# A change to a kernel

A Trainium2 kernel in raw Bass. Each change is traced through the code before it is run; then its result is given, and at the end why.

## The inputs

From the reference program:

~~~python
kernel_name = 'mk_prb_d1_jaxref_r4_178328'
_drawn_inputs = setup_inputs
def setup_inputs(seed: int=0):
    np.random.seed(seed)
    _w = jnp.asarray
    def _L0_attn_setup():
        import jax, jax.numpy as jnp
        import numpy as np
        B, T, C = (64, 64, 256)
        N_HEAD, HEAD_SIZE, KV_RANK = (16, 64, 128)
        BLOCK_SIZE = 64
        key = jax.random.key(seed)
        ks = jax.random.split(key, 5)
        HD = N_HEAD * HEAD_SIZE
        def init(k, shape):
            fan_in = shape[0]
            bound = 1.0 / np.sqrt(fan_in)
            return jax.random.uniform(k, shape, jnp.float32, -bound, bound)
        return {'x': jax.random.normal(ks[0], (B, T, C), jnp.float32), 'w_kv_down': init(ks[1], (C, KV_RANK)), 'w_kv_up': init(ks[2], (KV_RANK, 2 * HD)), 'w_q': init(ks[3], (C, HD)), 'w_out': init(ks[4], (HD, C))}
    _L0_attn_in = _L0_attn_setup()
    def _L0_ffn_setup():
        import jax, jax.numpy as jnp
        import numpy as np
        H = 256
        I = 128
        E = 8
        K = 2
        SI = I * 2
        B, S = (2, 256)
        def _mlp(x, gw, uw, dw):
            return jax.nn.silu(x @ gw.T) * (x @ uw.T) @ dw.T
        key = jax.random.key(seed)
        ks = jax.random.split(key, 9)
        s = 0.02
        return {'x': jax.random.normal(ks[0], (B, S, H), jnp.float32), 'gate_w': jax.random.normal(ks[1], (E, H), jnp.float32) * s, 'lb_bias': jnp.zeros((E,), jnp.float32), 'expert_gate_w': jax.random.normal(ks[2], (E, I, H), jnp.float32) * s, 'expert_up_w': jax.random.normal(ks[3], (E, I, H), jnp.float32) * s, 'expert_down_w': jax.random.normal(ks[4], (E, H, I), jnp.float32) * s, 'shared_gate_w': jax.random.normal(ks[5], (SI, H), jnp.float32) * s, 'shared_up_w': jax.random.normal(ks[6], (SI, H), jnp.float32) * s, 'shared_down_w': jax.random.normal(ks[7], (H, SI), jnp.float32) * s}
    _L0_ffn_in = _L0_ffn_setup()
    _d = {'L0_attn_x': _L0_attn_in['x'], 'L0_attn_w_kv_down': _L0_attn_in['w_kv_down'], 'L0_attn_w_kv_up': _L0_attn_in['w_kv_up'], 'L0_attn_w_q': _L0_attn_in['w_q'], 'L0_attn_w_out': _L0_attn_in['w_out'], 'L0_ffn_gate_w': _L0_ffn_in['gate_w'], 'L0_ffn_lb_bias': _L0_ffn_in['lb_bias'], 'L0_ffn_expert_gate_w': _L0_ffn_in['expert_gate_w'], 'L0_ffn_expert_up_w': _L0_ffn_in['expert_up_w'], 'L0_ffn_expert_down_w': _L0_ffn_in['expert_down_w'], 'L0_ffn_shared_gate_w': _L0_ffn_in['shared_gate_w'], 'L0_ffn_shared_up_w': _L0_ffn_in['shared_up_w'], 'L0_ffn_shared_down_w': _L0_ffn_in['shared_down_w']}
    _x0 = _d['L0_attn_x']
    _d['L0_attn_x'] = jax.random.normal(jax.random.fold_in(jax.random.key(seed), 1), (8, 512, 256), dtype=_x0.dtype)
    del _x0
    return _d
def setup_inputs(seed=0):
    import zlib
    import numpy as np
    out = dict(_drawn_inputs(seed))
    spreads = {'L0_ffn_lb_bias': (0.0, 0.8)}
    factors = {'L0_attn_w_q': 32.606,
     'L0_ffn_gate_w': 7.838,
     'L0_ffn_expert_gate_w': 6.781,
     'L0_ffn_expert_up_w': 6.696,
     'L0_ffn_expert_down_w': 6.707,
     'L0_ffn_shared_gate_w': 3.38,
     'L0_ffn_shared_up_w': 3.345,
     'L0_ffn_shared_down_w': 3.349,
     'L0_attn_w_kv_down': 4.183,
     'L0_attn_w_kv_up': 3.732,
     'L0_attn_w_out': 3.748}
    for name, (base, spread) in spreads.items():
        noise = np.random.default_rng([zlib.crc32(name.encode()), seed]).standard_normal(out[name].shape)
        drawn = base * np.exp(spread * noise) if base else spread * noise
        out[name] = jnp.asarray(drawn.astype(out[name].dtype))
    for name, factor in factors.items():
        out[name] = (out[name] * factor).astype(out[name].dtype)
    return out
~~~

## The kernel

This version passes the check below. Parts that the changes do not touch are left out, as marked.

~~~python
from contextlib import ExitStack
import concourse.bass as bass
from concourse import mybir
F32 = mybir.dt.float32
F32R = mybir.dt.float32r
BF16 = mybir.dt.bfloat16
U32 = mybir.dt.uint32
ALU = mybir.AluOpType
ACT = mybir.ActivationFunctionType
AX = mybir.AxisListType
NBATCH = 8
T = 512
C = 256
NH = 16
NE = 8
NW = NE + 2
EPS = 1e-5
MB = 512
NBLK = 23
TOKENS = NBATCH * T
NHT = NBATCH * NH
PT_AT = [0, 512, 896, 1152]
P_AT = [0, 128, 384, 768]
SPLIT_ORDER = [NE, NE + 1] + list(range(NE))
ROUTE_SUMS = 23
ROUTE_GAP = 12
ROUTE_OPS = 64
FIX_ORDER = [0, 1, 5, 2, 3, 6, 4, 7]
OWN = 5
NSEL = 16
SELECT_GAP = 5
LAG = {"exp": 2, "pt": 2, "y": 1, "yh": 2, "yl": 8, "q": 2, "k": 0, "sg": 2, "h": 0, "hh": 3, "hl": 9, "bt": 1,
       "rr": 6, "rb": 9, "max": 0}
AT = {"query": (0.3, 0.6), "key": (2.0, 2.0), "value": (1.1, 2.1), "out_part": (2.9, 0.8), "stats": -3.7,
      "scale": -2.2, "rows": -1.6, "first": 54.0, "last": 172.0, "split": -1.3, "experts": 24.0, "shared0": 18.0}
HELD = {"scores": 3, "transposes": 4, "attend": 3, "query": 4, "key": 1, "value": 2, "gate_up": 3, "out_part": 1,
        "down": 1, "recip_rows": 1, "block_rows": 4}
TAKERS = ("norm_rows", "gate_logits", "gate_columns", "latent", "query", "key", "value", "out_part", "gate_up", "down",
          "block_rows")
class Waits:
    def __init__(self, engine):
        self.engine = engine
        self.made = {}
    def wait_ge(self, sem, value):
        if value > self.made.get(id(sem), 0):
            self.made[id(sem)] = value
            self.engine.wait_ge(sem, value)
def work_order():
    ticks = [[]]
    fill, items, groups = {}, [], []
    def put(*piece):
        ticks[-1].append(piece)
    def tick(n=1):
        for _ in range(n):
            ticks.append([])
    def at(u, *piece):
        fill.setdefault(int(u // 1), []).append((u % 1, piece))
# ... lines 58 to 88 left out
    first_block, last_block = AT["first"], AT["last"]
# ... lines 90 to 101 left out
                rows = 2 * ((now - 0.5) // 2) - 1
                at(rows + 0.01, "block_rows", item[1], 0)
                at(rows + 0.02, "block_rows", item[1], 1)
            at(now, "gate_up", k, 0)
            at(now + 1, "gate_up", k, 1)
        for half_ in range(2):
            at(now + 3 + half_, "down", len(groups) - 1, half_)
        for k in range(k0, k0 + len(group)):
            at(max(now + 4.6, AT["experts"] + 18), "ring_load", k + 3)
    at(first_block - 4, "block_load", 0)
    for b in range(OWN):
        at(32 * b + 38, "store", b)
    for r, b in enumerate(FIX_ORDER):
        f = last_block + 8 + 9 * r
        for n in range(8):
            at(f + n, "rows_load", r, n)
            at(f + 4 + 0.7 * n, "combine", r, n)
        if b < OWN:
            at(f, "aside_load", r)
# ... lines 121 to 128 left out
    put("split_w", "q1")
    def place(u, end):
        for _, piece in sorted(fill.pop(u, []), key=lambda x: x[0]):
            if piece[0] == "ring_load" and piece[1] >= len(items):
                continue
            put(*piece)
            if piece[0] in TAKERS:
                tick()
            if end:
                tick(4)
        if u < 0:
            tick(3)
    for P in range(min(fill) // 4, max(fill) // 4 + 1):
        end = P > NHT // 2
# ... lines 143 to 162 left out
                if not h:
                    put("recip_rows", P)
                    tick()
            place(4 * P + 1 + 2 * h, end)
        if P >= NHT // 2 - 1:
            tick(8)
    tick(24)
    at_tick = next(i for i, t in enumerate(ticks) for p in t if p == ("routing",))
    for k in range(1, ROUTE_SUMS + 1):
        ticks[at_tick + k // 2].insert(0, ("route",))
    gap = ROUTE_SUMS + ROUTE_GAP
    ticks[at_tick + gap // 2].insert(0, ("totals",))
    for k in range(ROUTE_SUMS + 1, ROUTE_OPS + 1):
        ticks[at_tick + (k + ROUTE_GAP) // 2].append(("route",))
    end = ROUTE_OPS + ROUTE_GAP
    for i in range(NSEL):
        ticks[at_tick + end // 2 + 2 + SELECT_GAP * i].insert(0, ("select", i))
        ticks[at_tick + end // 2 + 8 + SELECT_GAP * i].append(("tokens", i))
    return ticks, items, groups
def attention_moe_kernel(nc, x, w_q, w_kvd, w_kvu, w_out, gate_w, lb_bias, w_moe, consts, out):
    ctx = ExitStack()
    with ctx:
        def sb(name, shape, dt=F32):
            return ctx.enter_context(nc.sbuf_tensor(name, shape, dt))
        def new_sem(name):
            return ctx.enter_context(nc.semaphore("s_" + name))
        wqH = sb("wqH", [128, 2, 1024], F32R)
        wqL = sb("wqL", [128, 2, 1024], F32R)
# ... lines 191 to 205 left out
        pt = sb("pt", [128, 4, 1280])
# ... lines 207 to 212 left out
        hh = sb("hh", [128, 3, 2, 512], F32R)
# ... lines 214 to 220 left out
        ones = sb("ones", [128, 128])
        st = sb("st", [128, 4, 6])
        mv = sb("mv", [128, 4, 2])
        ve = sb("ve", [128, 4])
        half = sb("half", [128, 4])
        rstd = sb("rstd", [128, 4])
        nmax = sb("nmax", [128, 4, 4])
        rs = sb("rs", [128, 4, 8])
        rr = sb("rr", [128, 4, 8])
        rrT = sb("rrT", [8, 2, 128])
        lg = sb("lg", [128, 32, 8])
        kc = sb("kc", [128, 232])
        hilo = sb("hilo", [128, 2, 64])
        ohA = sb("ohA", [128, 2, 4, 128], BF16)
        ohB = sb("ohB", [128, 2, 4, 184], BF16)
        m12 = sb("m12", [128, 64])
        m3 = sb("m3", [128, 32])
        e1 = sb("e1", [128, 8])
        wm = sb("wm", [128, 8])
        PS = [ctx.enter_context(nc.psum_tensor(f"PS{i}", [128, 512], F32)) for i in range(8)]
        xs_d = nc.dram_tensor("xs_scratch", [NBATCH, 128, 2048], F32)
        wm_d = nc.dram_tensor("wm_scratch", [NW * 128, 1536], F32)
        xn_d = nc.dram_tensor("xn_scratch", [TOKENS, C], F32)
        y_d = nc.dram_tensor("y_scratch", [NBLK * MB, C], F32)
        rr_d = nc.dram_tensor("rr_scratch", [4, 2, 4, 128], F32)
        part_d = nc.dram_tensor("part_scratch", [TOKENS, C], F32)
        d_xin = [new_sem(f"d_xin{i}") for i in range(2)]
        d_ident, d_mask, d_gw, d_lb, d_kc = (new_sem("d_" + n) for n in ("ident", "mask", "gw", "lb", "kc"))
# ... lines 249 to 253 left out
        d_tri = new_sem("d_tri")
# ... lines 255 to 265 left out
        p_xt, p_lgt, p_lgc, p_tot, p_tk, p_lat, p_q, p_k, p_v = (
            new_sem("p_" + n) for n in ("xt", "lgt", "lgc", "tot", "tk", "lat", "q", "k", "v"))
        p_S, p_T, p_rb, p_PV, p_out, p_bt, p_gu, p_dn = (
            new_sem("p_" + n) for n in ("S", "T", "rb", "PV", "out", "bt", "gu", "dn"))
        a_whi, a_xth, a_lgr, a_sig, a_lat, a_q, a_k, a_v, a_exp, a_pt, a_rb, a_yh, a_wo = (
            new_sem("a_" + n) for n in ("whi", "xth", "lgr", "sig", "lat", "q", "k", "v", "exp", "pt", "rb", "yh",
                                        "wo"))
        a_wm, a_bt, a_tanh, a_hh, a_ys = (new_sem("a_" + n) for n in ("wm", "bt", "tanh", "hh", "ys"))
        v_cst, v_wlo, v_st, v_mv, v_xn, v_xtl, v_lg, v_ro, v_tot, v_sel, v_tk, v_lat, v_q, v_k = (
            new_sem("v_" + n) for n in ("cst", "wlo", "st", "mv", "xn", "xtl", "lg", "ro", "tot", "sel", "tk", "lat", "q",
                                        "k"))
        v_max, v_pt, v_rr, v_y, v_bt, v_sg, v_h, v_add, v_fx = (
            new_sem("v_" + n) for n in ("max", "pt", "rr", "y", "bt", "sg", "h", "add", "fx"))
        g_cst, g_sel, g_ve, g_rstd, g_wm, g_wo, g_yl, g_hl = (
            new_sem("g_" + n) for n in ("cst", "sel", "ve", "rstd", "wm", "wo", "yl", "hl"))
        block = ctx.enter_context(nc.Block())
        ticks, items, groups = work_order()
        def walk():
            for i in range(len(ticks)):
                for lag in range(12, -1, -1):
                    if i >= lag:
                        for piece in ticks[i - lag]:
                            yield (lag, piece[0]) + tuple(piece[1:]) + (0,) * (3 - len(piece))
        added = {}
# ... lines 290 to 303 left out
        def last_add(b):
            return max(fixed[b, 0], fixed[b, 1])
        def split_done(i):
            q = SPLIT_ORDER.index(i)
            return d_wmd[q % 2], 16 * (q // 2 + 1)
        def down_done(k):
            return 2 * group_of[k] + 2
# ... lines 311 to 332 left out
        for at_tick, t in enumerate(ticks):
# ... lines 334 to 347 left out
        def bank(*piece):
            return bank_of[piece]
        def released(*piece):
            before = before_of[piece]
            if not before:
                return g_cst, 1
            return released_by[before[0]](*before[1:])
        wr_all = wr[:, :, :, :].rearrange("p s a n -> p (s a n)")
        hh_all = hh[:, :, :, :].rearrange("p s a n -> p (s a n)")
        xr_w = xr[:, :, :].rearrange("p a n -> p (a n)")[:, 0:768]
        raw_w = {
            "d": (rb[:, 0:256], w_kvd, wdH[:, :, :].rearrange("p c n -> p (c n)"), wdL[:, :, :].rearrange("p c n -> p (c n)")),
            "q0": (pp[:, 0, 0:1024], w_q[:, 0:1024], wqH[:, 0, :], wqL[:, 0, :]),
            "q1": (pp[:, 1, 0:1024], w_q[:, 1024:2048], wqH[:, 1, :], wqL[:, 1, :]),
            "k": (acc[:, 0, :, :].rearrange("p t n -> p (t n)"), w_kvu[:, 0:1024], wkH[:, :], wkL[:, :]),
            "v": (xr[:, :, :].rearrange("p a n -> p (a n)"), w_kvu[:, 1024:2048], wvH[:, :], wvL[:, :]),
        }
        rank, j512, below, jc, pcol, iota = (kc[:, i:j] for i, j in ((0, 8), (8, 16), (16, 80), (80, 103), (103, 104),
                                                                     (104, 232)))
        m1, m2 = m12[:, 0:32], m12[:, 32:64]
        hi, lo = hilo[:, 0, :], hilo[:, 1, :]
        lgf = lg[:, :, :].rearrange("p t e -> p (t e)")
        slot_of = lgf[:, 0:64].bitcast(U32)
        coef = lgf[:, 64:128]
        row_of = lgf[:, 128:151].bitcast(U32)
        token_of = lgf[:, 151:151 + 4 * NBLK].bitcast(U32)
        acc_flat = acc[:, :, :, :].rearrange("p b t n -> p (b t n)")
        sums = acc_flat[:, 2048:2048 + 184]
        ROUTE = ["s", "w", "c0", "c1", "A", "tot", "pos", "tri"]
        yr = xg[:, :, :, :].rearrange("p a c n -> p (a c n)").bitcast(F32)
        def rv(name, n=256):
            i = 1024 + 256 * ROUTE.index(name)
            return acc_flat[:, i:i + n]
        def rv3(name):
            return rv(name).rearrange("p (t e) -> p t e", e=8)
        def wr_flat(i):
            return wr_all[:, 2048 * i:2048 * i + 2048]
        def x_in(b):
            return acc[:, 1 + b % 2, :, :]
        def xT_part(b, c):
            if b < 1:
                return xs[:, 0, c, :], xs[:, 1, c, :]
            w = wr_flat(b % 2)
            return w[:, c * 512:c * 512 + 512], w[:, 1024 + c * 512:1536 + c * 512]
        def xs_ready(b):
            return (v_xtl, 2) if b < 1 else (d_xs, 16 * b)
        def scaled(b):
            return v_xn, 4 * b + 4
        def out_w(c):
            s = slice(c * 1024, c * 1024 + 1024)
            return (w_out[:, s],) + tuple(a[:, :, :].rearrange("p c n -> p (c n)")[:, s] for a in (woH, woL))
        def rows128(d):
            return d.rearrange("(t p) c -> p t c", p=128)
        def tile2(g):
            return g[:, :].rearrange("p (t n) -> p t n", t=2)
        def S_tiles(j):
            return (0, 1) if j == 0 else (j + 1,)
        def exps(n, t):
            P, h = divmod(n, 2)
            return 8 * P + (1 + 2 * h, 2 + 2 * h, 5 + h, 7 + h)[t]
        def pt_evictor(i, j):
            n = sum((a + b) % 2 == (i + j) % 2 for a in range(i + 1) for b in range(3 if a < i else j + 1))
            return (i + j) % 2 == 0, n
        def pt_done(i, j):
            on_scalar, n = pt_evictor(i, j)
            return (a_pt if on_scalar else v_pt), n
        def pt_part(i, j):
            at, n = ((0, 512), (512, 384), (896, 384))[j]
            return pt[:, i % 4, at:at + n]
        def hh_free(k):
            if k >= 3:
                return ((p_dn, down_done(k - 3)),)
            return tuple((sem, 16 if k < 2 else 16 * (NW // 2)) for sem in d_wmd)
        def f32(a):
            return a.bitcast(F32)
        def sync_program(e):
            w = Waits(e)
            e.dma_start(x_in(0), rows128(x[0])).then_inc(d_xin[0], 16)
            e.dma_start(ident[:, :], consts[:, 0:128]).then_inc(d_ident, 16)
            e.dma_start(hf[:, 0, 0:384], consts[:, 0:384]).then_inc(d_mask, 16)
            e.dma_start(hf[0:64, 1, 0:384], consts[64:128, 0:384]).then_inc(d_mask, 16)
            e.dma_start(hf[64:128, 1, 0:384], consts[0:64, 0:384]).then_inc(d_mask, 16)
            e.dma_start(gw[:, :, :], gate_w).then_inc(d_gw, 16)
            e.dma_start(lb[:, :], lb_bias).then_inc(d_lb, 16)
            e.dma_start(kc[:, :], consts[:, 384:616]).then_inc(d_kc, 16)
            for name in ("d", "q0", "q1", "k", "v"):
                if name == "q0":
                    w.wait_ge(d_xin[0], 16)
                e.dma_start(raw_w[name][0], raw_w[name][1]).then_inc(d_wraw[name], 16)
            e.dma_start(x_in(1), rows128(x[1])).then_inc(d_xin[1], 16)
            def moe_load(q):
                if q:
                    w.wait_ge(g_wm, q)
                else:
                    w.wait_ge(v_wlo, whi_at["v"])
                e.dma_start(xr_w, w_moe[SPLIT_ORDER[q]]).then_inc(d_wmraw, 16)
            for lag, kind, i, j in walk():
# ... lines 445 to 457 left out
                    w.wait_ge(p_q, 8 * i)
                    w.wait_ge(p_lat, i)
                    w.wait_ge(p_lgt, 1)
                    e.dma_start(f32(xs[:, :, :, :].rearrange("p a c n -> p (a c n)")), xs_d[i]).then_inc(d_xs, 16)
                elif kind == "routing" and lag == 0:
                    w.wait_ge(v_lg, NBATCH)
                    w.wait_ge(p_xt, 2 * NBATCH)
                    for b in (NBATCH - 2, NBATCH - 1):
                        w.wait_ge(d_xn[b % 2], 16 * (b // 2 + 1))
                    e.dma_start(rv("tri", 128), consts[:, 616:744]).then_inc(d_tri, 16)
                elif kind == "split_moe" and lag == 0 and i == 0:
                    moe_load(0)
                elif kind == "split_moe" and lag == 8:
                    s = i % 2
                    r = SPLIT_ORDER[i] * 128
                    w.wait_ge(g_wm, i + 1)
                    e.dma_start(wm_d[r:r + 128, :], f32(hh_all[:, 1536 * s:1536 * s + 1536])).then_inc(d_wmd[s], 16)
                    if i + 1 < NW:
                        moe_load(i + 1)
# ... lines 477 to 489 left out
                elif kind == "acc_load" and lag == 0:
                    if i >= 2:
                        w.wait_ge(d_store[i % 2], 16 * (i // 2))
                    elif i:
                        w.wait_ge(v_ro, ROUTE_OPS)
                    else:
                        w.wait_ge(g_wo, 2)
                    e.dma_start(acc[:, i % 2, :, :], rows128(x[i])).then_inc(d_acc[i % 2], 16)
                elif kind == "ring_load" and lag == 0 and items[i][0] == "s":
# ... lines 499 to 517 left out
                elif kind == "aside_load" and lag == 0:
# ... lines 519 to 522 left out
                    else:
                        w.wait_ge(d_y[0], 16 * NBLK)
                        w.wait_ge(d_y[1], 16 * NBLK)
                    e.dma_start(acc[:, 2, :, :], rows128(part_d[b * T:b * T + T, :])).then_inc(d_aside, 16)
                elif kind == "out_store" and lag == 0:
# ... lines 528 to 543 left out
        def tensor_program(e):
            w = Waits(e)
            def three(o, pairs, first=True, last=True):
                for i, (aH, aL, bH, bL) in enumerate(pairs):
                    e.matmul(o, aH, bH, start=first and i == 0, stop=False)
                    e.matmul(o, aH, bL, start=False, stop=False)
                    done = e.matmul(o, aL, bH, start=False, stop=last and i == len(pairs) - 1)
                return done
            for lag, kind, i, j in walk():
# ... lines 553 to 624 left out
                elif kind == "value":
# ... lines 626 to 630 left out
                    for n in range(2):
                        t = slice((2 * j + n) * 128, (2 * j + n) * 128 + 128)
                        done = three(g[:, n * 256:n * 256 + 256], [(lat[:, 0, t], lat[:, 1, t], wvH[:, s], wvL[:, s])])
                    done.then_inc(p_v, 1)
                elif kind == "latent":
                    w.wait_ge(*xs_ready(i))
# ... lines 637 to 640 left out
                elif kind == "out_part":
                    b, g4 = divmod(i, 4)
                    w.wait_ge(g_yl, 2 * i + 2)
                    w.wait_ge(g_wo, 2)
                    w.wait_ge(*free)
                    for n in range(2):
                        t = slice((2 * j + n) * 128, (2 * j + n) * 128 + 128)
                        done = three(g[:, 256 * n:256 * n + 256],
                                     [(yy[:, p, 0, t], yy[:, p, 1, t], woH[:, 2 * g4 + p, :], woL[:, 2 * g4 + p, :])
                                      for p in range(2)])
                    done.then_inc(p_out, 1)
                elif kind == "norm_rows":
                    w.wait_ge(*scaled(i))
                    w.wait_ge(d_ident, 16)
                    w.wait_ge(*free)
                    for t in range(4):
                        done = e.transpose(g[:, t * 128:t * 128 + 128], x_in(i)[:, t, j * 128:j * 128 + 128], ident[:, :])
                    done.then_inc(p_xt, 1)
                elif kind == "gate_logits":
                    w.wait_ge(v_xtl, 2 * i + 2)
# ... lines 661 to 663 left out
                elif kind == "gate_columns":
                    w.wait_ge(a_lgr, i + 1)
                    w.wait_ge(*free)
                    for t in range(4):
                        done = e.transpose(g[:, 8 * t:8 * t + 8], hf[0:8, 1, 128 * t:128 * t + 128], ident[0:8, 0:8])
                    done.then_inc(p_lgc, 1)
                elif kind == "totals":
                    g, g2 = bank("totals", 0, 0), bank("totals", 1, 0)
                    w.wait_ge(v_ro, ROUTE_SUMS)
                    w.wait_ge(g_cst, 1)
                    w.wait_ge(d_tri, 16)
                    w.wait_ge(*released("totals", 0, 0))
                    w.wait_ge(*released("totals", 1, 0))
                    e.matmul(g[:, 0:256], ones[:, :], rv("A"), start=True, stop=True)
                    e.matmul(g[:, 256:512], rv("tri", 128), rv("A"), start=True, stop=True).then_inc(p_tot, 1)
                    e.matmul(g2[:, 0:8], ones[:, :], e1[:, :], start=True, stop=True).then_inc(p_tot, 1)
                elif kind == "tokens":
                    w.wait_ge(v_sel, 5 * i + 5)
                    w.wait_ge(g_sel, i + 1)
                    w.wait_ge(*free)
                    for c in range(4):
                        done = e.matmul(g[:, 0:184], ohA[:, i % 2, c, :], ohB[:, i % 2, c, :], start=c == 0, stop=c == 3)
                    done.then_inc(p_tk, 1)
                elif kind == "block_rows":
                    w.wait_ge(d_xr, 64 * i + 64)
                    w.wait_ge(*free)
                    for t in range(4):
                        done = e.transpose(g[:, t * 128:t * 128 + 128], xr[:, t, j * 128:j * 128 + 128], ident[:, :])
                    done.then_inc(p_bt, 1)
                elif kind == "gate_up":
                    item = items[i]
# ... lines 695 to 706 left out
                elif kind == "down":
                    k0, n_items = groups[i]
                    w.wait_ge(g_hl, k0 + n_items)
                    w.wait_ge(*free)
                    for n in range(2):
                        t = slice((2 * j + n) * 128, (2 * j + n) * 128 + 128)
                        done = three(g[:, 256 * n:256 * n + 256],
                                     [(hh[:, k % 3, 0, t], hh[:, k % 3, 1, t], wr[:, k % 3, 0, 512:768],
                                       wr[:, k % 3, 1, 512:768]) for k in range(k0, k0 + n_items)])
                    done.then_inc(p_dn, 1)
        def scalar_program(e):
            w = Waits(e)
            def copy(o, i):
                return e.activation(o, i, ACT.Copy)
            for lag, kind, i, j in walk():
# ... lines 722 to 746 left out
                elif kind == "routing" and lag == 0:
                    w.wait_ge(v_lg, NBATCH)
                    w.wait_ge(p_xt, 2 * NBATCH)
                    for b in (NBATCH - 2, NBATCH - 1):
                        w.wait_ge(d_xn[b % 2], 16 * (b // 2 + 1))
                    e.activation(rv("s"), lgf, ACT.Exp, scale=-1.0).then_inc(a_sig, 1)
                elif kind == "latent" and lag == 0:
                    w.wait_ge(p_lat, i + 1)
# ... lines 755 to 831 left out
        def route_ops(e, w):
            count = [0]
            def own():
                if count[0]:
                    w.wait_ge(v_ro, count[0])
                count[0] += 1
            def tt(o, a, b, op):
                own()
                e.tensor_tensor(o, a, b, op).then_inc(v_ro, 1)
            def ts(o, a, s1, s2, op1, op2=None):
                own()
                if op2 is None:
                    e.tensor_scalar(o, a, s1, None, op1).then_inc(v_ro, 1)
                else:
                    e.tensor_scalar(o, a, s1, s2, op1, op2).then_inc(v_ro, 1)
            def reduce(o, a, op):
                own()
                e.tensor_reduce(o, a, AX.X, op).then_inc(v_ro, 1)
            def recip(o):
                own()
                e.reciprocal(o, o).then_inc(v_ro, 1)
            def cp(o, a):
                own()
                e.tensor_copy(o, a).then_inc(v_ro, 1)
            def bm(m):
                return m.unsqueeze(2).to_broadcast([128, 32, 8])
            def bt(m):
                return m.unsqueeze(1).to_broadcast([128, 32, 8])
# ... lines 860 to 969 left out
            own()
            e.tensor_scalar(be, be, pcol, None, ALU.add).then_inc(v_ro, 1)
            yield
            cp(row_of, be)
            assert count[0] == ROUTE_OPS, count[0]
            yield
        def vector_program(e):
            w = Waits(e)
            route = route_ops(e, w)
            def low(o, a, hi):
                return e.tensor_tensor(o, a, f32(hi), ALU.subtract)
            adds = fixed_parts = 0
# ... lines 982 to 988 left out
            for lag, kind, i, j in walk():
                if kind == "norm_stats" and lag == 0:
# ... lines 991 to 996 left out
                    if i:
                        w.wait_ge(*scaled(i - 1))
                        w.wait_ge(g_ve, i)
                    for t in range(4):
                        w.wait_ge(v_st, 4 * i + t + 1)
                        e.bn_aggr(mv[:, t, :], st[:, t, :]).then_inc(v_mv, 1)
                elif kind == "norm_scale" and lag == 0:
                    a = x_in(i)
                    w.wait_ge(g_rstd, i + 1)
                    for t in range(4):
                        e.tensor_scalar(a[:, t, :], a[:, t, :], mv[:, t, 0:1], rstd[:, t:t + 1], ALU.subtract,
                                        ALU.mult).then_inc(v_xn, 1)
                elif kind == "split_w" and lag == 0:
                    raw, _, oH, oL = raw_w[i]
# ... lines 1011 to 1016 left out
                elif kind == "gate_columns" and lag == 0:
                    w.wait_ge(p_lgc, i + 1)
                    w.wait_ge(d_lb, 16)
                    e.tensor_tensor(lg[:, 4 * i:4 * i + 4, :],
                                    bank(kind, i, j)[:, 0:32].rearrange("p (t e) -> p t e", e=8),
                                    lb[:, :].unsqueeze(1).to_broadcast([128, 4, 8]), ALU.add).then_inc(v_lg, 1)
                elif kind == "route" and lag == 0:
                    next(route)
                elif kind == "totals" and lag == 0:
                    g, g2 = bank("totals", 0, 0), bank("totals", 1, 0)
                    w.wait_ge(v_ro, ROUTE_SUMS)
                    w.wait_ge(p_tot, 1)
                    e.tensor_copy(rv("tot"), g[:, 0:256]).then_inc(v_tot, 1)
                    e.tensor_copy(rv("s"), g[:, 0:256]).then_inc(v_tot, 1)
                    e.tensor_copy(rv("pos"), g[:, 256:512]).then_inc(v_tot, 1)
                    w.wait_ge(p_tot, 2)
                    e.tensor_copy(wm[:, :], g2[:, 0:8]).then_inc(v_tot, 1)
                elif kind == "select" and lag == 0:
                    w.wait_ge(v_ro, ROUTE_OPS)
                    if i >= 2:
                        w.wait_ge(p_tk, i - 1)
                    e.tensor_tensor(ohA[:, i % 2, :, :], iota.unsqueeze(1).to_broadcast([128, 4, 128]),
                                    lo[:, 4 * i:4 * i + 4].unsqueeze(2).to_broadcast([128, 4, 128]),
                                    ALU.is_equal).then_inc(v_sel, 1)
                    for n in range(4 * i, 4 * i + 4):
                        e.tensor_scalar(ohB[:, i % 2, n % 4, 0:92], iota[:, 0:4 * NBLK], hi[:, n:n + 1], pcol, ALU.is_equal,
                                        ALU.mult).then_inc(v_sel, 1)
                elif kind == "tokens" and lag == 1:
                    w.wait_ge(p_tk, i + 1)
                    w.wait_ge(v_tk, i)
                    if i:
                        e.tensor_tensor(sums, bank(kind, i, j)[:, 0:184], sums, ALU.add).then_inc(v_tk, 1)
                    else:
                        w.wait_ge(v_ro, ROUTE_OPS)
                        e.tensor_copy(sums, bank(kind, i, j)[:, 0:184]).then_inc(v_tk, 1)
                    if i == NSEL - 1:
                        w.wait_ge(v_tk, NSEL)
                        e.scalar_tensor_tensor(token_of, sums[:, 92:184], 128.0, sums[:, 0:92], ALU.mult,
                                               ALU.add).then_inc(v_tk, 1)
                elif kind == "latent" and lag == 1:
                    w.wait_ge(a_lat, i + 1)
                    low(lat[:, 1, :], bank(kind, i, j)[:, :], lat[:, 0, :]).then_inc(v_lat, 1)
                elif kind == "query" and lag == LAG["q"]:
                    w.wait_ge(a_q, i + 1)
                    low(qk[:, i % 2, 1, 1, :], bank(kind, i, j)[:, :], qk[:, i % 2, 0, 1, :]).then_inc(v_q, 1)
                elif kind == "key" and lag == LAG["k"]:
                    w.wait_ge(a_k, i + 1)
                    e.scalar_tensor_tensor(qk[:, i % 2, 1, 0, :], bank(kind, i, j)[:, :], 0.125, f32(qk[:, i % 2, 0, 0, :]),
                                           ALU.mult, ALU.subtract).then_inc(v_k, 1)
                elif kind == "scores" and lag == LAG["max"]:
                    for h in range(2):
# ... lines 1068 to 1086 left out
                elif kind == "attend" and lag == LAG["y"]:
                    w.wait_ge(p_PV, i + 1)
                    w.wait_ge(d_rb, 32 * i + 32)
                    if i:
                        w.wait_ge(g_yl, i)
                    e.tensor_tensor(yf[:, :], bank(kind, i, j)[:, :], rb[:, :], ALU.mult).then_inc(v_y, 1)
                elif kind == "out_part" and lag == 0:
                    b = i // 4
# ... lines 1095 to 1098 left out
                    if b >= OWN:
                        w.wait_ge(v_fx, fixed_parts)
                    e.tensor_tensor(a, a, tile2(bank(kind, i, j)), ALU.add).then_inc(v_add, 1)
                    adds = added[kind, i, j]
                elif kind == "down" and lag == 0 and items[groups[i][0]][0] == "s":
# ... lines 1104 to 1108 left out
                    if b >= OWN:
                        w.wait_ge(v_fx, fixed_parts)
                    e.tensor_tensor(a, a, tile2(bank(kind, i, j)), ALU.add).then_inc(v_add, 1)
                    adds = added[kind, i, j]
                elif kind == "block_rows" and lag == LAG["bt"]:
                    w.wait_ge(a_bt, 2 * i + j + 1)
                    low(xg[:, 1, j, :], bank(kind, i, j)[:, :], xg[:, 0, j, :]).then_inc(v_bt, 1)
                elif kind == "gate_up" and lag == LAG["sg"] and j == 0:
                    t = hf[:, i % 2, :]
                    w.wait_ge(a_tanh, i + 1)
                    e.scalar_tensor_tensor(t, t, 1.0, bank(kind, i, j)[:, :], ALU.add, ALU.mult).then_inc(v_sg, 1)
                elif kind == "gate_up" and lag == LAG["h"] and j == 1:
                    t = hf[:, i % 2, :]
                    w.wait_ge(p_gu, 2 * i + 2)
                    w.wait_ge(v_sg, i + 1)
                    e.scalar_tensor_tensor(t, t, 0.5, bank(kind, i, j)[:, :], ALU.mult, ALU.mult).then_inc(v_h, 1)
                elif kind == "combine" and lag == 0:
                    b = FIX_ORDER[i]
# ... lines 1127 to 1137 left out
                    e.scalar_tensor_tensor(a, yr[:, 256 * j:256 * j + 256], coef[:, col:col + 1], a, ALU.mult,
                                           ALU.add).then_inc(v_fx, 1)
                    fixed_parts = 8 * i + j + 1
        def gpsimd_program(e):
            w = Waits(e)
            e.memset(ones[:, :], 1.0).then_inc(g_cst, 1)
            e.memset(half[:, :], -0.5).then_inc(g_cst, 1)
            for lag, kind, i, j in walk():
                if kind == "norm_stats" and lag == 0:
                    w.wait_ge(v_mv, 4 * i + 4)
                    if i:
                        w.wait_ge(g_rstd, i)
                    e.tensor_scalar(ve[:, :], mv[:, :, 1], EPS, None, ALU.add).then_inc(g_ve, 1)
                    w.wait_ge(g_ve, i + 1)
                    w.wait_ge(g_cst, 2)
                    if i:
                        w.wait_ge(*scaled(i - 1))
                    e.tensor_tensor(rstd[:, :], ve[:, :], half[:, :], ALU.pow).then_inc(g_rstd, 1)
                elif kind == "w_out" and lag == 12:
                    w.wait_ge(a_wo, i + 1)
                    e.tensor_tensor(out_w(i)[2], acc[:, 0, :, :].rearrange("p t n -> p (t n)"), f32(out_w(i)[1]),
                                    ALU.subtract).then_inc(g_wo, 1)
                elif kind == "split_moe" and lag == 6:
                    s = i % 2
                    w.wait_ge(a_wm, i + 1)
                    e.tensor_tensor(hh_all[:, 1536 * s + 768:1536 * s + 1536], xr_w,
                                    f32(hh_all[:, 1536 * s:1536 * s + 768]), ALU.subtract).then_inc(g_wm, 1)
                elif kind == "select" and lag == 0:
                    w.wait_ge(v_ro, ROUTE_OPS)
                    w.wait_ge(d_kc, 16)
                    if i >= 2:
                        w.wait_ge(p_tk, i - 1)
                    for n in range(4 * i, 4 * i + 4):
                        last = e.tensor_scalar(ohB[:, i % 2, n % 4, 92:184], iota[:, 0:4 * NBLK], hi[:, n:n + 1],
                                               float(n % 32), ALU.is_equal, ALU.mult)
                    last.then_inc(g_sel, 1)
                elif kind == "ring_load" and lag == 0 and items[i][0] == "r":
                    b = items[i][1]
                    w.wait_ge(v_ro, ROUTE_OPS)
                    w.wait_ge(d_wmd[0], 16 * (NW // 2))
                    w.wait_ge(d_wmd[1], 16 * (NW // 2))
                    w.wait_ge(p_dn, down_done(i - 3))
                    e.indirect_dma_start(f32(wr_all[:, 1536 * (i % 3):1536 * (i % 3) + 1536]), None, wm_d[:, :],
                                         bass.IndirectOffsetOnAxis(row_of[:, b:b + 1], 0)).then_inc(d_ring_r[i % 3], 16)
                elif kind == "block_load" and lag in (1, 3, 5, 7) or kind == "block_rows" and j == 1 and i + 1 < NBLK and (
                        lag in (4, 6, 8, 10)):
                    b, t = (i, lag // 2) if kind == "block_load" else (i + 1, lag // 2 - 2)
                    w.wait_ge(v_tk, NSEL + 1)
                    for s in range(2):
                        w.wait_ge(d_xn[s], 16 * 4)
                    w.wait_ge(g_wm, NW)
                    if b:
                        w.wait_ge(p_bt, 2 * b)
                    n = 4 * b + t
                    e.indirect_dma_start(xr[:, t, :], None, xn_d[:, :],
                                         bass.IndirectOffsetOnAxis(token_of[:, n:n + 1], 0)).then_inc(d_xr, 16)
                elif kind == "rows_load" and lag == 0:
                    if i:
                        w.wait_ge(v_fx, 8 * (i - 1) + j + 1)
                    else:
                        w.wait_ge(p_gu, 2 * routed_item[NBLK - 1] + 2)
                        w.wait_ge(d_y[0], 16 * NBLK)
                        w.wait_ge(d_y[1], 16 * NBLK)
                    t, k = divmod(j, 2)
                    col = 32 * k + 4 * FIX_ORDER[i] + t
                    e.indirect_dma_start(yr[:, 256 * j:256 * j + 256], None, y_d[:, :],
                                         bass.IndirectOffsetOnAxis(slot_of[:, col:col + 1], 0)).then_inc(d_yr[j], 16)
                elif kind == "gate_up" and lag == LAG["hl"] and j == 1:
# ... lines 1206 to 1208 left out
                    e.tensor_tensor(hh[:, i % 3, 1, :], hf[:, i % 2, :], f32(hh[:, i % 3, 0, :]),
                                    ALU.subtract).then_inc(g_hl, 1)
                elif kind == "attend" and lag == LAG["yl"]:
                    w.wait_ge(a_yh, i + 1)
                    if i >= 2:
                        w.wait_ge(p_out, 2 * (i // 2))
                    e.tensor_tensor(yy[:, i % 2, 1, :], yf[:, :], f32(yy[:, i % 2, 0, :]), ALU.subtract).then_inc(g_yl, 1)
        @block.sync
        def _(eng):
            sync_program(eng)
        @block.scalar
        def _(eng):
            scalar_program(eng)
        @block.vector
        def _(eng):
            vector_program(eng)
        @block.gpsimd
        def _(eng):
            gpsimd_program(eng)
        @block.tensor
        def _(eng):
            tensor_program(eng)
def kernel(**inputs):
# ... lines 1232 to 1234 left out
    a = {k: np.asarray(v) for k, v in inputs.items()}
    def rows(w, n):
        return np.ascontiguousarray(w.reshape(n, 128, -1).transpose(1, 0, 2).reshape(128, -1))
    gates = np.concatenate([a["L0_ffn_expert_gate_w"], a["L0_ffn_shared_gate_w"].reshape(2, 128, C)])
    ups = np.concatenate([a["L0_ffn_expert_up_w"], a["L0_ffn_shared_up_w"].reshape(2, 128, C)])
    downs = np.concatenate([a["L0_ffn_expert_down_w"],
                            a["L0_ffn_shared_down_w"].reshape(C, 2, 128).transpose(1, 0, 2)])
    w_moe = np.concatenate(
        [w.transpose(0, 2, 1).reshape(NW, 2, 128, 128).transpose(0, 2, 1, 3).reshape(NW, 128, 256) for w in (gates, ups)]
        + [downs.transpose(0, 2, 1)], axis=2)
    consts = np.zeros((128, 744), np.float32)
    consts[:, 0:128] = np.eye(128)
    consts[:, 128:384] = np.where(np.arange(256)[None, :] > np.arange(128)[:, None], -3e38, 0.0)
    consts[:, 384:392] = 8 - np.arange(8)
    consts[:, 392:400] = MB * np.arange(8)
    consts[:, 400:464] = np.tril(np.ones((8, 8)), -1).reshape(1, 64)
    consts[:, 464:487] = np.arange(NBLK)
    consts[:, 487] = np.arange(128)
    consts[:, 488:616] = np.arange(128)
    consts[:, 616:744] = np.triu(np.ones((128, 128)), 1)
    arrays = {
        "x": a["L0_attn_x"],
        "w_q": rows(a["L0_attn_w_q"], 2),
        "w_kvd": rows(a["L0_attn_w_kv_down"], 2),
        "w_kvu": a["L0_attn_w_kv_up"],
        "w_out": rows(a["L0_attn_w_out"], 8),
        "gate_w": a["L0_ffn_gate_w"].T.reshape(2, 128, NE).transpose(1, 0, 2),
        "lb_bias": np.tile(a["L0_ffn_lb_bias"][None, :], (128, 1)),
        "w_moe": w_moe,
# ... lines 1264 to 1267 left out
    args = [nc.dram_tensor(k, v.shape, mybir.dt.from_np(v.dtype), kind="ExternalInput").ap() for k, v in arrays.items()]
    args.append(nc.dram_tensor("out_0", (NBATCH, T, C), F32, kind="ExternalOutput").ap())
# ... lines 1270 to 1273 left out
~~~

## The check

Each version is built for the chip and then run in the instruction-level simulator with its race detector on. The run must end, and the outputs must be finite and agree with the reference within bounds. A version can fail by a data race, a semaphore race, a deadlock, NaN or inf, wrong values, a read of memory that it has not written, or a refusal by the build. The simulator fills memory that was never written with NaN and refuses most reads of bytes that still belong to an earlier tile.

## Change 1, to the kernel above

~~~diff
--- before.py
+++ after.py
@@ -25,14 +25,15 @@
 ROUTE_SUMS = 23
 ROUTE_GAP = 12
 ROUTE_OPS = 64
+ROUTE_TICKS = 0.7
 FIX_ORDER = [0, 1, 5, 2, 3, 6, 4, 7]
 OWN = 5
 NSEL = 16
-SELECT_GAP = 5
-LAG = {"exp": 2, "pt": 2, "y": 1, "yh": 2, "yl": 8, "q": 2, "k": 0, "sg": 2, "h": 0, "hh": 3, "hl": 9, "bt": 1,
+SELECT_GAP = 3
+LAG = {"exp": 2, "pt": 2, "y": 1, "yh": 4, "yl": 8, "q": 2, "k": 0, "sg": 2, "h": 0, "hh": 3, "hl": 9, "bt": 1,
        "rr": 6, "rb": 9, "max": 0}
 AT = {"query": (0.3, 0.6), "key": (2.0, 2.0), "value": (1.1, 2.1), "out_part": (2.9, 0.8), "stats": -3.7,
-      "scale": -2.2, "rows": -1.6, "first": 54.0, "last": 172.0, "split": -1.3, "experts": 24.0, "shared0": 18.0}
+      "scale": -2.2, "rows": -1.6, "first": 54.0, "last": 172.0, "split": -1.3, "experts": 23.0, "shared0": 18.0}
 HELD = {"scores": 3, "transposes": 4, "attend": 3, "query": 4, "key": 1, "value": 2, "gate_up": 3, "out_part": 1,
         "down": 1, "recip_rows": 1, "block_rows": 4}
 TAKERS = ("norm_rows", "gate_logits", "gate_columns", "latent", "query", "key", "value", "out_part", "gate_up", "down",
@@ -108,7 +109,6 @@
             at(now + 3 + half_, "down", len(groups) - 1, half_)
         for k in range(k0, k0 + len(group)):
             at(max(now + 4.6, AT["experts"] + 18), "ring_load", k + 3)
-    at(first_block - 4, "block_load", 0)
     for b in range(OWN):
         at(32 * b + 38, "store", b)
     for r, b in enumerate(FIX_ORDER):
@@ -169,15 +169,16 @@
     tick(24)
     at_tick = next(i for i, t in enumerate(ticks) for p in t if p == ("routing",))
     for k in range(1, ROUTE_SUMS + 1):
-        ticks[at_tick + k // 2].insert(0, ("route",))
+        ticks[at_tick + int(k * ROUTE_TICKS)].insert(0, ("route",))
     gap = ROUTE_SUMS + ROUTE_GAP
-    ticks[at_tick + gap // 2].insert(0, ("totals",))
+    ticks[at_tick + int(gap * ROUTE_TICKS)].insert(0, ("totals",))
     for k in range(ROUTE_SUMS + 1, ROUTE_OPS + 1):
-        ticks[at_tick + (k + ROUTE_GAP) // 2].append(("route",))
-    end = ROUTE_OPS + ROUTE_GAP
+        ticks[at_tick + int((k + ROUTE_GAP) * ROUTE_TICKS)].append(("route",))
+    end = at_tick + int((ROUTE_OPS + ROUTE_GAP) * ROUTE_TICKS)
     for i in range(NSEL):
-        ticks[at_tick + end // 2 + 2 + SELECT_GAP * i].insert(0, ("select", i))
-        ticks[at_tick + end // 2 + 8 + SELECT_GAP * i].append(("tokens", i))
+        ticks[end + 2 + SELECT_GAP * i].insert(0, ("select", i))
+        ticks[end + 8 + SELECT_GAP * i].append(("tokens", i))
+    ticks[end + 10 + SELECT_GAP * (NSEL - 1)].append(("block_load", 0))
     return ticks, items, groups
 def attention_moe_kernel(nc, x, w_q, w_kvd, w_kvu, w_out, gate_w, lb_bias, w_moe, consts, out):
     ctx = ExitStack()
@@ -229,10 +230,10 @@
         rr = sb("rr", [128, 4, 8])
         rrT = sb("rrT", [8, 2, 128])
         lg = sb("lg", [128, 32, 8])
-        kc = sb("kc", [128, 232])
+        kc = sb("kc", [128, 264])
         hilo = sb("hilo", [128, 2, 64])
-        ohA = sb("ohA", [128, 2, 4, 128], BF16)
-        ohB = sb("ohB", [128, 2, 4, 184], BF16)
+        ohA0 = sb("ohA", [128, 4, 128])
+        ohB = sb("ohB", [128, 2, 4, 4 * NBLK])
         m12 = sb("m12", [128, 64])
         m3 = sb("m3", [128, 32])
         e1 = sb("e1", [128, 8])
@@ -276,8 +277,8 @@
                                         "k"))
         v_max, v_pt, v_rr, v_y, v_bt, v_sg, v_h, v_add, v_fx = (
             new_sem("v_" + n) for n in ("max", "pt", "rr", "y", "bt", "sg", "h", "add", "fx"))
-        g_cst, g_sel, g_ve, g_rstd, g_wm, g_wo, g_yl, g_hl = (
-            new_sem("g_" + n) for n in ("cst", "sel", "ve", "rstd", "wm", "wo", "yl", "hl"))
+        g_cst, g_ve, g_rstd, g_wm, g_wo, g_yl, g_hl = (
+            new_sem("g_" + n) for n in ("cst", "ve", "rstd", "wm", "wo", "yl", "hl"))
         block = ctx.enter_context(nc.Block())
         ticks, items, groups = work_order()
         def walk():
@@ -362,8 +363,8 @@
             "k": (acc[:, 0, :, :].rearrange("p t n -> p (t n)"), w_kvu[:, 0:1024], wkH[:, :], wkL[:, :]),
             "v": (xr[:, :, :].rearrange("p a n -> p (a n)"), w_kvu[:, 1024:2048], wvH[:, :], wvL[:, :]),
         }
-        rank, j512, below, jc, pcol, iota = (kc[:, i:j] for i, j in ((0, 8), (8, 16), (16, 80), (80, 103), (103, 104),
-                                                                     (104, 232)))
+        rank, j512, below, jc, pcol, iota, token = (kc[:, i:j] for i, j in (
+            (0, 8), (8, 16), (16, 80), (80, 103), (103, 104), (104, 232), (232, 264)))
         m1, m2 = m12[:, 0:32], m12[:, 32:64]
         hi, lo = hilo[:, 0, :], hilo[:, 1, :]
         lgf = lg[:, :, :].rearrange("p t e -> p (t e)")
@@ -372,7 +373,8 @@
         row_of = lgf[:, 128:151].bitcast(U32)
         token_of = lgf[:, 151:151 + 4 * NBLK].bitcast(U32)
         acc_flat = acc[:, :, :, :].rearrange("p b t n -> p (b t n)")
-        sums = acc_flat[:, 2048:2048 + 184]
+        sums = acc_flat[:, 2048:2048 + 4 * NBLK]
+        ohA = ohA0[:, :, :], acc_flat[:, 2304:2816].rearrange("p (n s) -> p n s", n=4)
         ROUTE = ["s", "w", "c0", "c1", "A", "tot", "pos", "tri"]
         yr = xg[:, :, :, :].rearrange("p a c n -> p (a c n)").bitcast(F32)
         def rv(name, n=256):
@@ -429,7 +431,7 @@
             e.dma_start(hf[64:128, 1, 0:384], consts[0:64, 0:384]).then_inc(d_mask, 16)
             e.dma_start(gw[:, :, :], gate_w).then_inc(d_gw, 16)
             e.dma_start(lb[:, :], lb_bias).then_inc(d_lb, 16)
-            e.dma_start(kc[:, :], consts[:, 384:616]).then_inc(d_kc, 16)
+            e.dma_start(kc[:, :], consts[:, 384:648]).then_inc(d_kc, 16)
             for name in ("d", "q0", "q1", "k", "v"):
                 if name == "q0":
                     w.wait_ge(d_xin[0], 16)
@@ -464,7 +466,7 @@
                     w.wait_ge(p_xt, 2 * NBATCH)
                     for b in (NBATCH - 2, NBATCH - 1):
                         w.wait_ge(d_xn[b % 2], 16 * (b // 2 + 1))
-                    e.dma_start(rv("tri", 128), consts[:, 616:744]).then_inc(d_tri, 16)
+                    e.dma_start(rv("tri", 128), consts[:, 648:776]).then_inc(d_tri, 16)
                 elif kind == "split_moe" and lag == 0 and i == 0:
                     moe_load(0)
                 elif kind == "split_moe" and lag == 8:
@@ -679,10 +681,9 @@
                     e.matmul(g2[:, 0:8], ones[:, :], e1[:, :], start=True, stop=True).then_inc(p_tot, 1)
                 elif kind == "tokens":
                     w.wait_ge(v_sel, 5 * i + 5)
-                    w.wait_ge(g_sel, i + 1)
                     w.wait_ge(*free)
                     for c in range(4):
-                        done = e.matmul(g[:, 0:184], ohA[:, i % 2, c, :], ohB[:, i % 2, c, :], start=c == 0, stop=c == 3)
+                        done = e.matmul(g[:, 0:4 * NBLK], ohA[i % 2][:, c, :], ohB[:, i % 2, c, :], start=c == 0, stop=c == 3)
                     done.then_inc(p_tk, 1)
                 elif kind == "block_rows":
                     w.wait_ge(d_xr, 64 * i + 64)
@@ -1035,24 +1036,23 @@
                     w.wait_ge(v_ro, ROUTE_OPS)
                     if i >= 2:
                         w.wait_ge(p_tk, i - 1)
-                    e.tensor_tensor(ohA[:, i % 2, :, :], iota.unsqueeze(1).to_broadcast([128, 4, 128]),
+                    e.tensor_tensor(ohA[i % 2], iota.unsqueeze(1).to_broadcast([128, 4, 128]),
                                     lo[:, 4 * i:4 * i + 4].unsqueeze(2).to_broadcast([128, 4, 128]),
                                     ALU.is_equal).then_inc(v_sel, 1)
                     for n in range(4 * i, 4 * i + 4):
-                        e.tensor_scalar(ohB[:, i % 2, n % 4, 0:92], iota[:, 0:4 * NBLK], hi[:, n:n + 1], pcol, ALU.is_equal,
-                                        ALU.mult).then_inc(v_sel, 1)
+                        e.tensor_scalar(ohB[:, i % 2, n % 4, :], iota[:, 0:4 * NBLK], hi[:, n:n + 1],
+                                        token[:, n % 32:n % 32 + 1], ALU.is_equal, ALU.mult).then_inc(v_sel, 1)
                 elif kind == "tokens" and lag == 1:
                     w.wait_ge(p_tk, i + 1)
                     w.wait_ge(v_tk, i)
                     if i:
-                        e.tensor_tensor(sums, bank(kind, i, j)[:, 0:184], sums, ALU.add).then_inc(v_tk, 1)
+                        e.tensor_tensor(sums, bank(kind, i, j)[:, 0:4 * NBLK], sums, ALU.add).then_inc(v_tk, 1)
                     else:
                         w.wait_ge(v_ro, ROUTE_OPS)
-                        e.tensor_copy(sums, bank(kind, i, j)[:, 0:184]).then_inc(v_tk, 1)
+                        e.tensor_copy(sums, bank(kind, i, j)[:, 0:4 * NBLK]).then_inc(v_tk, 1)
                     if i == NSEL - 1:
                         w.wait_ge(v_tk, NSEL)
-                        e.scalar_tensor_tensor(token_of, sums[:, 92:184], 128.0, sums[:, 0:92], ALU.mult,
-                                               ALU.add).then_inc(v_tk, 1)
+                        e.tensor_copy(token_of, sums).then_inc(v_tk, 1)
                 elif kind == "latent" and lag == 1:
                     w.wait_ge(a_lat, i + 1)
                     low(lat[:, 1, :], bank(kind, i, j)[:, :], lat[:, 0, :]).then_inc(v_lat, 1)
@@ -1162,15 +1162,6 @@
                     w.wait_ge(a_wm, i + 1)
                     e.tensor_tensor(hh_all[:, 1536 * s + 768:1536 * s + 1536], xr_w,
                                     f32(hh_all[:, 1536 * s:1536 * s + 768]), ALU.subtract).then_inc(g_wm, 1)
-                elif kind == "select" and lag == 0:
-                    w.wait_ge(v_ro, ROUTE_OPS)
-                    w.wait_ge(d_kc, 16)
-                    if i >= 2:
-                        w.wait_ge(p_tk, i - 1)
-                    for n in range(4 * i, 4 * i + 4):
-                        last = e.tensor_scalar(ohB[:, i % 2, n % 4, 92:184], iota[:, 0:4 * NBLK], hi[:, n:n + 1],
-                                               float(n % 32), ALU.is_equal, ALU.mult)
-                    last.then_inc(g_sel, 1)
                 elif kind == "ring_load" and lag == 0 and items[i][0] == "r":
                     b = items[i][1]
                     w.wait_ge(v_ro, ROUTE_OPS)
@@ -1242,7 +1233,7 @@
     w_moe = np.concatenate(
         [w.transpose(0, 2, 1).reshape(NW, 2, 128, 128).transpose(0, 2, 1, 3).reshape(NW, 128, 256) for w in (gates, ups)]
         + [downs.transpose(0, 2, 1)], axis=2)
-    consts = np.zeros((128, 744), np.float32)
+    consts = np.zeros((128, 776), np.float32)
     consts[:, 0:128] = np.eye(128)
     consts[:, 128:384] = np.where(np.arange(256)[None, :] > np.arange(128)[:, None], -3e38, 0.0)
     consts[:, 384:392] = 8 - np.arange(8)
@@ -1251,7 +1242,8 @@
     consts[:, 464:487] = np.arange(NBLK)
     consts[:, 487] = np.arange(128)
     consts[:, 488:616] = np.arange(128)
-    consts[:, 616:744] = np.triu(np.ones((128, 128)), 1)
+    consts[:, 616:648] = 128 * np.arange(32)[None, :] + np.arange(128)[:, None]
+    consts[:, 648:776] = np.triu(np.ones((128, 128)), 1)
     arrays = {
         "x": a["L0_attn_x"],
         "w_q": rows(a["L0_attn_w_q"], 2),
~~~

### Trace

1. The hunks, in diff order.
 - Constants: `ROUTE_TICKS = 0.7` added, `SELECT_GAP` 5 to 3, `LAG["yh"]` 2 to 4, `AT["experts"]` 24 to 23.
 - `work_order`: `block_load 0` leaves unit `first_block - 4`.
 - The tail of `work_order`: ticks of `route`, `totals`, `select`, `tokens`, and `block_load 0` at `end + 10 + 45`.
 - SBUF: `kc` 232 to 264 columns; `ohA` BF16 two-deep becomes `ohA0` fp32 one-deep; `ohB` becomes fp32 `[128,2,4,92]`.
 - `g_sel` removed.
 - `token = kc[:, 232:264]`; `sums` 184 to 92 columns; second `ohA` half at `acc_flat[:, 2304:2816]`.
 - DMAs of `kc` and `tri`: new `consts` columns.
 - PE `tokens`: one wait fewer, fp32 operands, 92 columns.
 - Vector `select` and `tokens`: operands, widths, final copy. GpSimd `select` removed.
 - Host `consts`: 776 columns.

2. Space. Old `ohA` is 2·4·128·2 = 2048 B; new `ohA0` is 4·128·4 = 2048 B. Old `ohB` is 2·4·184·2 = 2944 B; new is 2·4·92·4 = 2944 B. `kc` grows by 128 B. Several allocations are left out, so no total can be formed; the growth is one small row.

3. Constants. `consts[:, 384:648]` is 264 columns and fills `kc[:, 0:264]`. Host columns 616:648 land at `kc` 232:264, which is `token`. The triangle is written at 648:776 and read by `consts[:, 648:776]` into `rv("tri", 128)`. Both are 128 wide, and the earlier columns keep their places.

4. Values. The old pair summed `pcol` and `float(n % 32)` separately and formed 128·high + low. The new table holds 128·(n%32) + p. For n = 33, p = 5 both give 133. For n = 63, p = 127 both give 4095. Could precision be lost? Operands are now fp32, the one-hot factor is 0 or 1, and at most one row should match a slot. Bf16 would have rounded 4095, but neither tile is bf16 now. `e.tensor_copy(token_of, sums)` converts fp32 integers to U32, 92 columns on each side. Slots with no token stay 0, as before.

5. Legality. Stationary `ohA[i % 2][:, c, :]` is [128,128] fp32 and moving `ohB` is [128,92] fp32: the same dtype, with 368 B of output per partition in one bank. Vector `tensor_scalar` takes two pointer scalars, `hi[:, n:n+1]` and `token[:, ...]`. The Trainium skill's "Scalar operands" section asks that two [P,1] scalars in one instruction share a dtype; both are fp32. `ohB` is written in full over its 92 columns, so nothing unwritten reaches the PE.

6. Does the second `ohA` half overwrite live bytes? `rv` gives s 1024, w 1280, c0 1536, c1 1792, A 2048, tot 2304, pos 2560, tri 2816. Columns 2304:2816 are exactly `tot` and `pos`; `sums` is 2048:2140, inside A, and the triangle begins where the half ends. The printed writers of tot and pos are Vector copies in `totals`, and the PE `totals` matmuls read only A, tri, ones and e1. `select` 0 first does `w.wait_ge(v_ro, ROUTE_OPS)`, so all 64 route ops have completed before `select` 1 writes there. The bodies that read tot and pos are in left-out lines of `route_ops`, but every op there increments `v_ro`.

7. Later users of that region. `acc_load` writes `acc[:, i % 2]`, columns 0:2048 only. `aside_load` writes `acc[:, 2]`, columns 2048:3072. Its printed branch waits for `d_y` at 16·NBLK on both semaphores, so all expert blocks have been stored. Those need the gathers, which wait `v_tk` 17, which needs `p_tk` 16. Every PE read of the half is therefore complete. The other branch is left out. Earlier contents of `acc[:, 2]` as `x_in(1)` are guarded before the routing as they were.

8. Ring of two. `select` i with i >= 2 waits `p_tk` i−1, so tokens i−2 has read its half. For i = 2: `p_tk` 1, tokens 0. For i = 15: `p_tk` 14, tokens 13. On the PE, `v_sel` 5i+5 counts one `ohA` write and four `ohB` writes per select: 5 at i = 0, 80 at i = 15. GpSimd no longer writes `ohB`, so the `g_sel` wait has nothing left to protect. The removed `d_kc` wait served GpSimd's own read of `iota`. Vector already read `iota` and `pcol` from the same DMA, and `token` arrives under the same completion; its own `d_kc` wait sits in left-out lines.

9. Tick arithmetic. Route 23 is at int(16.1) = 16. `totals` is at int(24.5 or just under) = 24. Route 24 is at int(25.2) = 25. Route 64 is at int(53.2) = 53. `end` is 53 past `at_tick`, and `select` 0 is at 55. The generator is stepped 64 times, with totals strictly between 23 and 24.

10. Does the shorter gap close a cycle? `select` i+2 is at end + 2 + 3(i+2) = end + 8 + 3i, the very tick of `tokens` i. `select` is inserted first, `tokens` appended last. Vector stops at `select` i+2 on `p_tk` i+1; the PE must reach `tokens` i, which waits `v_sel` 5i+5 from `select` i, six ticks earlier. A cycle would need a PE piece up to `tokens` i, or the bank of `tokens` i, to wait, directly or through another engine, on a Vector piece that comes after `select` i+2. The printed lag-0 Vector outputs are `key`, `scores` max, `out_part`, `down`, `gate_up` j=1. `walk` runs larger lags first, so in that tick the evictions with lag >= 1 precede the select. `place` calls `tick()` after each taker, so `key` is in a tick before the `scores` placed after it, and a bank held one tick is released by an earlier tick. The `tokens` i−1 eviction is at T−2. No printed edge closes the loop; the bank allocator is left out.

11. `block_load 0` is at end + 55 = at_tick + 108, with lags 1 to 7. `tokens` 15 is at at_tick + 106 and its copy to `token_of` at 107, so GpSimd's `v_tk` 17 is met first. Previously `tokens` 15 stood at 38 + 8 + 75 = 121 past `at_tick`, and in the passing order it had to come before PE `block_rows` 0, or that wait on `d_xr` would never end. Now the last gather is at 115, still earlier. GpSimd also waits `g_wm` NW, incremented by itself at `split_moe` lag 6. If any split came after tick at_tick + 109, GpSimd would block on itself. The split positions and that of `routing` are in left-out lines of `work_order`. `AT["experts"]` moves by −1, apparently to bring them forward, and `ring_load` is bounded by `experts + 18` = 41, nine units before the old load at 50.

12. `yh` at lag 4. Vector writes `yf` at lag 1, GpSimd reads `yy` half 0 and `yf` at lag 8 after `a_yh`. The next `yf` write waits `g_yl` i. Lag 4 lies between 1 and 8, so the tick order is kept; the accesses themselves are ordered by the waits, and the scalar body is left out.

13. Weighing. Values, shapes, scalar dtypes and the two-deep ring agree. The riskiest new access is `ohA[1]` over tot and pos, closed by `w.wait_ge(v_ro, ROUTE_OPS)` in `select`. The remaining exposure is a deadlock from the moved `block_load 0` or the tighter select spacing, whose placement lines are partly unseen. The forecast is a pass.

Verdict before the run: it passes the check (chance of passing: 82 in 100).

### Result

The version passed the check. It also gave the right result on a Trainium2 chip.

## Why change 1 passed

A near version was refused by the build:

~~~text
AssertionError: tensor_tensor on nc.gpsimd: is_equal with in0 dt.float32, in1 dt.float32 and out dt.float32 has no Pool-engine datapath: with a floating-point out the Pool engine runs only pow, or add, subtract and mult on floating-point inputs (neuron-cc: NCC_IBIR766 "the Pool engine only supports pow/add/subtract/mult for float TensorTensor", or NCC_IXCG966 / NCC_IXCG083 when in0 is a 32- or 64-bit integer); use nc.vector.tensor_tensor
  line 1267, in kernel: attention_moe_kernel(nc, *args)
  line 1221, in attention_moe_kernel: @block.gpsimd
  line 1223, in _: gpsimd_program(eng)
  line 1167, in gpsimd_program: e.tensor_tensor(ohA[i % 2], iota.unsqueeze(1).to_broadcast([128, 4, 128]),
~~~

From that version to this one (the hunks that bear on the fault; 2 others are left out):

~~~diff
--- before.py
+++ after.py
@@ -277,6 +278,6 @@
         v_max, v_pt, v_rr, v_y, v_bt, v_sg, v_h, v_add, v_fx = (
             new_sem("v_" + n) for n in ("max", "pt", "rr", "y", "bt", "sg", "h", "add", "fx"))
-        g_cst, g_sel, g_ve, g_rstd, g_wm, g_wo, g_yl, g_hl = (
-            new_sem("g_" + n) for n in ("cst", "sel", "ve", "rstd", "wm", "wo", "yl", "hl"))
+        g_cst, g_ve, g_rstd, g_wm, g_wo, g_yl, g_hl = (
+            new_sem("g_" + n) for n in ("cst", "ve", "rstd", "wm", "wo", "yl", "hl"))
         block = ctx.enter_context(nc.Block())
         ticks, items, groups = work_order()
@@ -680,6 +681,5 @@
                     e.matmul(g2[:, 0:8], ones[:, :], e1[:, :], start=True, stop=True).then_inc(p_tot, 1)
                 elif kind == "tokens":
-                    w.wait_ge(v_sel, 4 * i + 4)
-                    w.wait_ge(g_sel, i + 1)
+                    w.wait_ge(v_sel, 5 * i + 5)
                     w.wait_ge(*free)
                     for c in range(4):
@@ -1037,4 +1037,7 @@
                     if i >= 2:
                         w.wait_ge(p_tk, i - 1)
+                    e.tensor_tensor(ohA[i % 2], iota.unsqueeze(1).to_broadcast([128, 4, 128]),
+                                    lo[:, 4 * i:4 * i + 4].unsqueeze(2).to_broadcast([128, 4, 128]),
+                                    ALU.is_equal).then_inc(v_sel, 1)
                     for n in range(4 * i, 4 * i + 4):
                         e.tensor_scalar(ohB[:, i % 2, n % 4, :], iota[:, 0:4 * NBLK], hi[:, n:n + 1],
@@ -1160,12 +1163,4 @@
                     e.tensor_tensor(hh_all[:, 1536 * s + 768:1536 * s + 1536], xr_w,
                                     f32(hh_all[:, 1536 * s:1536 * s + 768]), ALU.subtract).then_inc(g_wm, 1)
-                elif kind == "select" and lag == 0:
-                    w.wait_ge(v_ro, ROUTE_OPS)
-                    w.wait_ge(d_kc, 16)
-                    if i >= 2:
-                        w.wait_ge(p_tk, i - 1)
-                    e.tensor_tensor(ohA[i % 2], iota.unsqueeze(1).to_broadcast([128, 4, 128]),
-                                    lo[:, 4 * i:4 * i + 4].unsqueeze(2).to_broadcast([128, 4, 128]),
-                                    ALU.is_equal).then_inc(g_sel, 1)
                 elif kind == "ring_load" and lag == 0 and items[i][0] == "r":
                     b = items[i][1]
~~~

The printed near version shows one easy way to break this change. It built the one-hot rows on `nc.gpsimd` with `e.tensor_tensor(ohA[i % 2], ..., ALU.is_equal)`, and the build refused that instruction. By the message, with a floating-point output a Pool tensor_tensor runs only pow, or add, subtract and mult on floating-point inputs. That rule comes from the message.

In this version the same `tensor_tensor` stands in the Vector `select` branch with `.then_inc(v_sel, 1)`, and the GpSimd `select` branch is gone. The PE wait matches: one `ohA` write and four `ohB` writes give `w.wait_ge(v_sel, 5 * i + 5)`, which is 80 at i = 15. No wait on the removed `g_sel` remains.

The riskiest new storage is `ohA[1]` at `acc_flat[:, 2304:2816]`, over `tot` and `pos`. The code's `w.wait_ge(v_ro, ROUTE_OPS)` before the first select closes it, since all 64 counted route ops are then done. Reuse of both halves is held by `w.wait_ge(p_tk, i - 1)`.

The passing kernel already ran this compare on Vector. Its GpSimd select work was `tensor_scalar`, a different instruction from the refused one.

The trace in hindsight. Steps 6 and 8 decided it: the overlay and the ring of two close on printed waits.

Step 10 is false in "The printed lag-0 Vector outputs are `key`, `scores` max, `out_part`, `down`, `gate_up` j=1": `norm_scale`, `split_w`, `gate_columns` and `combine` also write at lag 0, and `gate_columns` reads a bank there.

Step 5 tested the `tensor_scalar` operands but not the engine of the `is_equal` `tensor_tensor`, where the near version broke.

Steps 10 and 11 left a deadlock open, resting on the unseen bank allocator and split placement; step 11 also guessed at the purpose of `AT["experts"]`. The simulator pass settles that doubt for the checker, and the chip run gave the right result.

To carry over. When one-hot building is redistributed between Vector and GpSimd, check the opcode with its output dtype against what the Pool engine runs, then recount the semaphore the consumer waits on and find the wait that frees any overlaid storage.
